# A change to a kernel

A Trainium2 kernel in raw Bass. Each change is traced through the code before it is run; then its result is given, and at the end why.

## The inputs

From the reference program:

~~~python
kernel_name = 'mk_audio_tower_d2_tok_audfeat256_r4_0ecc2e'
~~~

The reference program's inputs, by name, type and shape:

~~~text
x: float32 [8, 4, 750]
L0_tok_conv_w: float32 [9, 4, 4, 3]
L0_tok_conv_b: float32 [9, 4]
L0_tok_bn_gamma: float32 [9, 4]
L0_tok_bn_beta: float32 [9, 4]
L0_tok_bn_mean: float32 [9, 4]
L0_tok_bn_var: float32 [9, 4]
L0_tok_out_w: float32 [64, 4, 1]
L0_tok_out_b: float32 [64]
L0_attn_Q: float32 [8, 32, 64]
L0_attn_K: float32 [8, 32, 64]
L0_attn_VO: float32 [8, 64, 64]
L0_ffn_gate_w: float32 [64, 8]
L0_ffn_gate_b: float32 [8]
L0_ffn_w1: float32 [8, 64, 256]
L0_ffn_b1: float32 [8, 256]
L0_ffn_w2: float32 [8, 256, 64]
L0_ffn_b2: float32 [8, 64]
L1_attn_pos_phases: float32 [4096, 32]
L1_attn_window_deltas: float32 [5]
L1_attn_mc_w: float32 [64, 64]
L1_attn_mc_b: float32 [64]
L1_attn_hop_w1: float32 [96, 64]
L1_attn_hop_b1: float32 [64]
L1_attn_hop_w2: float32 [64, 132]
L1_attn_hop_b2: float32 [132]
L1_attn_cpe_w: float32 [64, 32]
L1_attn_cpe_b: float32 [32]
L1_attn_ve_w: float32 [64, 64]
L1_attn_ve_b: float32 [64]
L1_attn_kce_w: float32 [64, 64]
L1_attn_kce_b: float32 [64]
L1_attn_ksk_w1: float32 [128, 64]
L1_attn_ksk_b1: float32 [64]
L1_attn_ksk_w2: float32 [64, 32]
L1_attn_ksk_b2: float32 [32]
L1_attn_sg_w1: float32 [64, 32]
L1_attn_sg_b1: float32 [32]
L1_attn_sg_w2: float32 [32, 1]
L1_attn_sg_b2: float32 [1]
L1_attn_ln_g: float32 [64]
L1_attn_ln_b: float32 [64]
L1_attn_out_w: float32 [64, 64]
L1_attn_out_b: float32 [64]
L1_ffn_router_w1: float32 [64, 32]
L1_ffn_router_b1: float32 [32]
L1_ffn_router_w2: float32 [32, 6]
L1_ffn_router_b2: float32 [6]
L1_ffn_expert_w1: float32 [6, 64, 64]
L1_ffn_expert_b1: float32 [6, 64]
L1_ffn_expert_w2: float32 [6, 64, 64]
L1_ffn_expert_b2: float32 [6, 64]
L1_ffn_expert_w3: float32 [6, 64, 64]
L1_ffn_expert_b3: float32 [6, 64]
~~~

## The kernel

This version passes the check below. Parts that the changes do not touch are left out, as marked.

~~~python
from contextlib import ExitStack
import concourse.bass as bass
import numpy as np
from concourse import mybir
F32 = mybir.dt.float32
BF16 = mybir.dt.bfloat16
U32 = mybir.dt.uint32
ALU = mybir.AluOpType
ACT = mybir.ActivationFunctionType
AX = mybir.AxisListType.X
B, CIN, L, D = 8, 4, 750, 64
NP, NJ, R = 4, 6, 125
NT, NG = NP * NJ, NP * NJ * 2
HALF = L // 2
THIRD = L // 3
NB, KT = 9, 3
NS, SEG = 3, 250
# ... lines 18 to 24 left out
E1 = 6
# ... lines 26 to 28 left out
MAGIC = 12582912.0
C1 = 6.28125
# ... lines 31 to 39 stand in the diff
        def sb(name, shape, dt=F32):
            return ctx.enter_context(nc.sbuf_tensor(name, shape, dt))[tuple(slice(None) for _ in shape)]
# ... lines 42 to 45 left out
        H = sb("H", [R, NP, NJ, 2, D])
        XN = sb("XN", [R, NP, NJ, 2, D])
        XT = sb("XT", [128, NP * L])
        ident = sb("ident", [128, 128])
# ... lines 50 to 56 left out
        bias = sb("bias", [128, NBIAS])
        iota8 = sb("iota8", [R, 8])
# ... lines 59 to 65 left out
        W, at = {}, 0
# ... lines 67 to 75 left out
        ASIZE = 37660
        arena = sb("arena", [128, ASIZE])
        def view(at, shape, dt=F32, parts=128):
            n = int(np.prod(shape))
            w = n if dt != BF16 else (n + 1) // 2
            assert at + w <= ASIZE, (at, shape)
            v = arena[0:parts, at:at + w]
            if dt != F32:
                v = v.bitcast(dt)
            if len(shape) > 1:
                dims = [f"d{i}" for i in range(len(shape))]
                v = v.rearrange(f"p ({' '.join(dims)}) -> p {' '.join(dims)}", **dict(zip(dims[1:], shape[1:])))
            return v, at + w
        Fw, at = view(0, [NB * KT, 160], parts=96)
        Wout, at = view(at, [NS * B, D], parts=96)
        P4, at = view(at, [256], parts=4)
        W96, at = view(at, [256], parts=96)
        xc, at = view(at, [SEG], parts=96)
        xs, at = view(at, [SEG], parts=96)
        xr, at = view(at, [SEG], parts=96)
        bmask, at = view(at, [B], parts=96)
        m24, at = view(at, [NS * B], parts=96)
        R4, at = view(at, [96], parts=4)
        bn, at = view(at, [3, NB], parts=96)
        ppt, at = view(at, [NJ * R], parts=PP)
        outb, at = view(at, [D], parts=R)
        phases, at = view(at, [NJ * PP + WN], parts=R)
        ppx, at = view(at, [NJ, PP], parts=R)
        qload, at = view(at, [2, 2, 192])
        voload, at = view(at, [2, 4, D])
        early = [("hop1b", 128), ("kskb", 128), ("kcet", 128), ("kce", 64), ("kb1", 1), ("kceb", 1)]
        wearly, at = view(at, [sum(n for _, n in early)])
# ... lines 108 to 116 left out
        QH, at = view(0, [B, 2, L])
        KH, at = view(at, [B, 2, L])
        CT, at = view(at, [2, 4, L])
        PR, at = view(at, [4, 2, 2 * THIRD], parts=R)
        NS_, at = view(at, [3, THIRD], BF16)
        MX, at = view(at, [2, 2, 4], parts=R)
        M1, at = view(at, [2, 4], parts=R)
        MR, at = view(at, [2, 4], parts=R)
        NM, at = view(at, [2, 12], BF16, parts=R)
        MT, at = view(at, [2, 126], BF16, parts=12)
        RD, at = view(at, [2, 4], parts=R)
        OT, at = view(at, [8, D], parts=R)
        OC, at = view(at, [2, 8, D + 1], parts=R)
        RC, at = view(at, [2, 8], parts=R)
        OR, at = view(at, [D], parts=R)
        XSQ, at = view(at, [NJ, D], parts=R)
        lnb, at = view(at, [4, NJ], parts=R)
        LG, at = view(at, [NJ, E0], parts=R)
        LD, at = view(at, [NJ, E0], parts=R)
        EQ, at = view(at, [NJ, E0], parts=R)
        OH, at = view(at, [NJ, E0], parts=R)
        SO, at = view(at, [NJ + 1, E0], parts=R)
        PX, at = view(at, [NJ, E0], parts=R)
        r1, at = view(at, [9, NJ], parts=R)
        w1p, at = view(0, [4, F0])
        w2e, at = view(at, [E0, 2, D])
        XB, at = view(at, [4, 8, 128])
        XBT, at = view(at, [4, 2 * CH])
        HM, at = view(at, [2, 2, 2, 2 * CH])
        YT, at = view(at, [4, 2 * CH])
        msk = SQ[:, 0, :]
        mski = msk.bitcast(U32)
        assert at <= ASIZE - 3 * 768
        HG, at = view(0, [2 * L])
# ... lines 151 to 160 stand in the diff
        QF, at = view(at, [8, 2 * R])
        PT, at = view(at, [4, 4, PH, PP], parts=R)
        UV, at = view(at, [2, 4, PP], parts=R)
        UT, at = view(at, [2, 4, PP], parts=R)
        SM, at = view(at, [4, 2, 2, R], parts=R)
        ST, at = view(at, [2, NJ, 2, D])
        WS, at = view(at, [NG * PH], parts=R)
        WA, at = view(at, [3, NG * PH], parts=R)
        WE, at = view(at, [2 * NJ * PH, WN], parts=R)
        WX, at = view(at, [2 * NJ * PH, WN], parts=R)
        GA, at = view(at, [6, NG], parts=R)
# ... lines 172 to 192 stand in the diff
                S[n] = ctx.enter_context(nc.semaphore(n))
        sem(*[f"bank_full{i}" for i in range(8)], *[f"bank_free{i}" for i in range(8)])
# ... lines 195 to 201 left out
            "att_h", "rc_ready", "lnb_sum", "lnb_x", "lnb_ssq", "lnb_done", "onehot_sum", "pos_ready", "memory", "big_set", "dma_prep")
        sem("late_zero", "w_late", "big", "route_ld", "route_ex", "onehot", "slots", "scattered", "xb_loaded0", "xb_loaded1", "xb_loaded2", "xb_loaded3",
# ... lines 204 to 210 stand in the diff
        jobs = {}
        def take(pe, name):
            k = len(jobs)
            jobs[name] = k
            if k >= 8:
                pe.wait_ge(free[k % 8], k // 8)
            return bank[k % 8], full[k % 8]
        def filled(eng, name):
            k = jobs[name]
            eng.wait_ge(full[k % 8], k // 8 + 1)
            return bank[k % 8], free[k % 8]
        def emptied(eng, name):
            k = jobs[name]
            eng.wait_ge(free[k % 8], k // 8 + 1)
# ... lines 225 to 233 left out
        def over(ap, n, width):
            return ap.unsqueeze(2).to_broadcast([ap.shape[0], n, width])
        def rows(ap, n):
            return ap.unsqueeze(1).to_broadcast([ap.shape[0], n, ap.shape[1]])
        taps = []
        for i in range(NB):
            mm = [(2, 0, 0, SEG, 0)]
            for tap, shift in ((1, 2 ** i), (0, 2 ** (i + 1))):
                q, r = divmod(shift, SEG)
                if q < NS:
                    mm.append((tap, q, r, SEG, 0))
                if q + 1 < NS and r:
# ... lines 246 to 251 stand in the diff
                  ("cosines", 0), ("chunk", 0)]
        for x in range(NT + 14):
            p, k = divmod(x, NJ)
# ... lines 255 to 269 left out
            for p in range(NP):
                k = x - NJ * (p + 1) - 2
# ... lines 272 to 282 stand in the diff
                lns.append((2, b - 1))
            if b == 1:
                lns += [(1, 3), (1, 3 + NP)]
        lns.append((2, B - 1))
        ln_at = {x: k for k, x in enumerate(lns)}
        NQ = 12 * B
# ... lines 289 to 292 left out
            return b, u % 4, u // 4
# ... lines 294 to 304 stand in the diff
            return [("proj", p, g, qk, th) for qk in range(2) for th in range(2)]
        proj_at = {(0, 1 + i): job for i, job in enumerate(projections(0, 1))}
        for p in range(1, NP):
# ... lines 308 to 326 left out
        def side_jobs(x):
# ... lines 328 to 331 left out
            if b > 0:
# ... lines 333 to 338 left out
                if s >= 24 and s % 2 == 0:
                    found.append(("scatter", b - 1, (s - 24) // 2))
            return found
# ... lines 342 to 348 stand in the diff
                  ("weigh", b), ("pos", b), ("slots", b)] + [("scatter", b, j) for j in range(NJ)]
        order = before + [job for x in range(3 * NQ) for job in
# ... lines 351 to 361 left out
        wd = []
# ... lines 363 to 371 left out
        for a in range(2):
# ... lines 373 to 395 left out
            for at_, name, n in ((CVB + 128 * a, "mc_b", 64), (CVB + 128 * a + 64, "ve_b", 64),
                                 (KSB + 32 * a, "cpe_b", 32), (KSB + 64 + 32 * a, "ksk_b2", 32),
                                 (GTB + a, "sg_b2", 1), (AOB + 132 * a, "hop_b2", 132)):
                wd.append((bias[:, at_:at_ + n], t["L1_attn_" + name].partition_broadcast(128)))
# ... lines 400 to 406 stand in the diff
        prep.append((W["kce"][0:64, :], t["L1_attn_kce_w"]))
        prep.append((ppx[:, :, :], t["L1_attn_pos_phases"][0:L].rearrange("(j r) p -> r j p", r=R)))
        block = ctx.enter_context(nc.Block())
        @block.tensor
        def _(pe):
# ... lines 412 to 416 left out
            for i in range(NB):
# ... lines 418 to 434 left out
                if i == 5:
                    ps, done = take(pe, "kcet")
                    pe.transpose(ps[0:64, 0:64], W["kce"][0:64, :], ident[0:64, 0:64]).then_inc(done, 1)
# ... lines 438 to 674 left out
            def tokens(p, h):
# ... lines 676 to 679 left out
                for i in range(NJ * p + 3 * h, NJ * p + 3 * h + 3):
                    cols = slice(i * R, (i + 1) * R)
# ... lines 682 to 689 left out
            def gate_sums(p):
                pe.wait_ge(S["gate"], p + 1)
# ... lines 692 to 695 left out
            def features(x):
# ... lines 697 to 701 left out
                for a in range(2):
                    ps, done = take(pe, ("qf", x, a))
                    pe.transpose(ps[:, 0:R], QQ[:, g + a, :], ident[0:R, 0:R])
                    pe.transpose(ps[:, R:2 * R], FF[:, g + a, :], ident[0:R, 0:R]).then_inc(done, 1)
# ... lines 706 to 738 left out
            def product(p):
                for h in range(2):
                    emptied(pe, ("xt", 2, p, h))
                for h in range(2):
                    ps, done = take(pe, ("product", p, h))
                    for n in range(3):
                        c = p * L + (3 * h + n) * R
# ... lines 746 to 751 stand in the diff
                    transposes(x, xn_tile, event[2], S["lnx"] if x == 2 else S[f"normed{x}"])
# ... lines 753 to 762 left out
                elif kind == "retrieved":
# ... lines 764 to 817 stand in the diff
                sp.dma_start(xc[32 * s:32 * s + 32, :],
# ... lines 819 to 824 left out
            sp.dma_start(P4[:, OW:OW + D], t["L0_tok_out_w"].rearrange("v c o -> c (v o)")).then_inc(S["dma_conv"], 16)
            sp.dma_start(outb[:, :], t["L0_tok_out_b"].partition_broadcast(R)).then_inc(S["dma_conv"], 16)
            sp.wait_ge(S["zeroed"], 1)
# ... lines 828 to 831 left out
            sp.wait_ge(S["zeroed"], 2)
            for dst, src in prep:
                sp.dma_start(dst, src).then_inc(S["dma_prep"], 16)
            for dst, src in wd:
                sp.dma_start(dst, src).then_inc(S["dma_weights"], 16)
# ... lines 837 to 846 left out
            sp.wait_ge(S["st_done"], 6 * NQ)
            sp.dma_start(w1p[0:64], t["L0_ffn_w1"][0:4].rearrange("e d f -> d e f")).then_inc(S["w_late"], 16)
            sp.dma_start(w1p[64:128], t["L0_ffn_w1"][4:8].rearrange("e d f -> d e f")).then_inc(S["w_late"], 16)
            sp.dma_start(w2e.rearrange("f e h d -> f (e h) d"),
                         t["L0_ffn_w2"].rearrange("e (h f) d -> f (e h) d", h=2)).then_inc(S["w_late"], 16)
            sp.wait_ge(S["scattered"], 16 * NG)
# ... lines 853 to 856 left out
            for e in range(4):
                emptied(sp, ("yb", e, 0))
                emptied(sp, ("yb", e, 1))
                sp.dma_start(ybuf[2 * e * ROWS:2 * (e + 1) * ROWS].rearrange("(r c) d -> r (c d)", r=128),
                             XB[:, e].rearrange("r c x -> r (c x)")).then_inc(S["y_stored"], 16)
# ... lines 862 to 879 stand in the diff
            def link(ins):
                n_[0] += 1
                ins.then_inc(S["pool_chain"], 1)
                pool.wait_ge(S["pool_chain"], n_[0])
# ... lines 884 to 887 left out
            pool.affine_select(out=v, in_=v, compare_op=ALU.not_equal, fill=1.0, base=0,
                               pattern=[[0, NS * B], [-1, CIN]], channel_multiplier=1).then_inc(S["consts"], 1)
            masks = [bmask[32 * s:32 * s + 32, :] for s in range(NS)] + [m24]
            for v in masks:
                link(pool.affine_select(out=v, in_=v, compare_op=ALU.is_ge, fill=0.0, base=0,
                                        pattern=[[-CIN, v.shape[1]]], channel_multiplier=1))
                link(pool.affine_select(out=v, in_=v, compare_op=ALU.is_ge, fill=0.0, base=CIN - 1,
                                        pattern=[[CIN, v.shape[1]]], channel_multiplier=-1))
# ... lines 896 to 901 left out
            pool.affine_select(out=ident[:, :], in_=ident[:, :], compare_op=ALU.not_equal, fill=1.0, base=0,
                               pattern=[[-1, 128]], channel_multiplier=1).then_inc(S["consts"], 1)
            pool.affine_select(out=triu[:, :], in_=triu[:, :], compare_op=ALU.is_ge, fill=0.0, base=0,
                               pattern=[[1, 128]], channel_multiplier=-1)
# ... lines 906 to 913 left out
            pool.tensor_copy(identb[:, :], ident[:, :]).then_inc(S["consts"], 1)
            pool.iota(out=iota8[:, :], pattern=[[1, E0]], base=-E0, channel_multiplier=0,
                      allow_small_or_imprecise_dtypes=True).then_inc(S["consts"], 1)
# ... lines 917 to 919 left out
            for h2 in range(2):
                v = vox[:, :, 65 * h2 + 64:65 * h2 + 65]
                ins = pool.affine_select(out=v, in_=v, compare_op=ALU.not_equal, fill=1.0, base=-(63 + 64 * h2),
                                         pattern=[[0, 4], [0, 1]], channel_multiplier=1)
# ... lines 924 to 934 left out
            for p in range(2):
                for h in range(2):
                    pool.wait_ge(full[jobs[("xt", 0, p, h)] % 8], jobs[("xt", 0, p, h)] // 8 + 1)
                values_ready(p)
            for job in order:
                kind = job[0]
                if kind == "score" and job[2] == 5:
                    q = job[1]
                    pool.wait_ge(S["mx_ready"], q + 1)
                    if q >= 2:
                        pool.wait_ge(S["ring_full"], ring_at[("shift", q - 2)] + 1)
# ... lines 946 to 1007 left out
                elif kind == "scatter":
                    _, b, j = job
# ... lines 1010 to 1032 left out
            pool.iota(out=pos1, pattern=[[1, L]], base=1, channel_multiplier=0,
                      allow_small_or_imprecise_dtypes=True).then_inc(S["pos"], 1)
# ... lines 1035 to 1041 left out
            def chunk(q):
# ... lines 1043 to 1063 left out
                pool.tensor_tensor(v, v, over(GA[:, 0, 4 * q:4 * q + 4], 4, D), ALU.mult).then_inc(S["ff"], 1)
            for event in events:
# ... lines 1066 to 1077 left out
                elif kind == "normalize" and x == 2:
# ... lines 1079 to 1081 left out
                    pool.tensor_tensor(pairs(XN, p), pairs(XN, p), rows(bias[0:R, LNB:LNB + D], 12), ALU.add)\
                        .then_inc(S["lnx"], 1)
# ... lines 1084 to 1092 stand in the diff
                ps, done = filled(act, ("conv", i))
                if i == 0:
                    act.wait_ge(S["w96"], 1)
                act.activation(xr, ps[0:96, 0:SEG], ACT.Relu, bias=W96[:, PAR + i:PAR + i + 1]).then_inc(done, 1)
                if i == 4:
                    for qk in range(2):
                        for a in range(2):
                            ps, done = filled(act, ("qkp", qk, a))
                            act.wait_ge(S["zeroed"], 2)
                            act.activation(qkp[:, a, qk, :], ps[:, 0:256], ACT.Copy).then_inc(done, 1)
                if i == 5:
                    ps, done = filled(act, "kcet")
                    act.activation(W["kcet"][0:64, 0:64], ps[0:64, 0:64], ACT.Copy)
                    act.activation(W["kcet"][0:64, 64:128], ps[0:64, 0:64], ACT.Copy).then_inc(done, 1)
                    ps2, done2 = filled(act, "kb")
                    act.activation(W["kb"], ps2[:, 0:1], ACT.Identity, bias=W["kb1"]).then_inc(done2, 1)
# ... lines 1109 to 1143 left out
            def projected(job):
                _, p, g, qk, th, a = job
# ... lines 1146 to 1164 left out
            def copied(job):
                _, b, j, h = job
# ... lines 1167 to 1197 left out
            for kind, e in ffn_order:
                if kind == "h1":
                    for fh in range(2):
                        for nn in range(2):
                            ps, done = filled(act, ("h1", e, 0, fh, nn))
                            act.activation(HM[:, e % 2, 0, fh, nn * CH:(nn + 1) * CH], ps[:, 0:CH], ACT.Relu,
                                           bias=W["b1"][:, 2 * e + fh:2 * e + fh + 1]).then_inc(done, 1)
                elif kind == "y":
                    for nn in range(2):
                        ps, done = filled(act, ("y", e, nn))
                        act.activation(YT[:, e, nn * CH:(nn + 1) * CH], ps[:, 0:CH], ACT.Identity,
                                       bias=W["b2"][:, e:e + 1]).then_inc(done, 1)
                else:
                    copy_out(("yb", e, 0), XB[0:RW, e, 0:4, :].rearrange("r c d -> r (c d)"))
            def hidden(p):
                for th in range(2):
# ... lines 1214 to 1216 left out
                    for name, dst, b_, w in (("sg", SG, W["sgb1"], 64), ("ksk", KG, W["kb"], 128)):
                        ps, done = filled(act, (name, p, th))
                        act.activation(dst[0:w, own], ps[0:w, 0:HALF], ACT.Gelu, bias=b_[0:w, :]).then_inc(done, 1)
            def squash(p):
# ... lines 1221 to 1227 left out
                act.activation(GA[:, 0, g], GA[:, 1, g], ACT.Sigmoid).then_inc(S["gate"], 1)
            def window(p):
                act.wait_ge(S["warg"], p + 1)
                act.activation(WE, WE, ACT.Exp).then_inc(S["wexp"], 1)
# ... lines 1232 to 1235 left out
            def cosines(p):
# ... lines 1237 to 1239 left out
                for i, x in enumerate(phases_of(p, TC, TK)):
                    act.wait_ge(S["absd"], 2 * p + i + 1)
                    act.activation(x, x, ACT.Sin, bias=halfpi[0:R, :], scale=-PI).then_inc(S["cosines"], 1)
# ... lines 1243 to 1256 left out
            def feature_tiles(x):
                for a in range(2):
                    ps, done = filled(act, ("qf", x, a))
                    if x >= 4:
                        k = jobs[("ret", x - 4)]
                        act.wait_ge(full[k % 8], k // 8 + 1)
                    act.activation(QF[:, (2 * x + a) % 8, :], ps[:, 0:2 * R], ACT.Copy).then_inc(done, 1)
            def retrieved_out(x):
                p, j = divmod(x, NJ)
                ps, done = filled(act, ("ret", x))
# ... lines 1267 to 1272 stand in the diff
                    squares(x, event[2], xn_flat(event[2]))
# ... lines 1274 to 1287 left out
                elif kind == "features":
# ... lines 1289 to 1318 stand in the diff
            def link(ins):
                n_[0] += 1
                ins.then_inc(S["dve_chain"], 1)
                dve.wait_ge(S["dve_chain"], n_[0])
# ... lines 1323 to 1341 left out
            dve.sem_inc(S["w96"], 1)
            dve.sem_inc(done96, 1)
            for i in range(NB):
# ... lines 1345 to 1358 left out
                if i == 6:
                    x0, x1 = phases, trig[:, 0, :]
# ... lines 1361 to 1367 left out
                    dve.scalar_tensor_tensor(x1, x0, -1.0, x0, ALU.mult, ALU.max).then_inc(S["trig_r"], 1)
# ... lines 1369 to 1377 left out
            dve.wait_ge(free[k % 8], k // 8 + 1)
# ... lines 1379 to 1570 left out
            def chunk(q):
# ... lines 1572 to 1583 left out
                dve.reduce_sum(UV[:, 1], PT[:, 2].rearrange("r g h p -> r g p h"), AX).then_inc(S["uv"], 1)
# ... lines 1585 to 1598 left out
            def masked(x):
                p, j = divmod(x, NJ)
                for k2 in range(2):
                    ps, done = filled(dve, ("sm", x, k2))
                    if x >= 4 and k2 == 0:
                        k = jobs[("ret", x - 4)]
                        dve.wait_ge(full[k % 8], k // 8 + 1)
                    dve.tensor_tensor(SM[:, x % 4, k2], ps[0:R, 0:2 * R].rearrange("r (a c) -> r a c", a=2), mask,
                                      ALU.mult).then_inc(done, 1)
                if j < NJ - 1:
                    ps, done = filled(dve, ("state", x))
                    for c in range(2):
# ... lines 1611 to 1615 left out
                            ins = dve.tensor_tensor(ST[r, p % 2, j + 1], ST[r, p % 2, j], delta, ALU.add)
# ... lines 1617 to 1622 stand in the diff
                    routed(x)
# ... lines 1624 to 1647 left out
                elif kind == "centre":
# ... lines 1649 to 1651 left out
                    for h in range(2 if x == 3 else 0):
                        emptied(dve, ("product", p, h))
# ... lines 1654 to 1707 stand in the diff
        'L1_attn_pos_phases', 'L1_attn_window_deltas', 'L1_attn_mc_w', 'L1_attn_mc_b', 'L1_attn_hop_w1',
# ... lines 1709 to 1727 left out
~~~

## The check

Each version is built for the chip and then run in the instruction-level simulator with its race detector on. The run must end, and the outputs must be finite and agree with the reference within bounds. A version can fail by a data race, a semaphore race, a deadlock, NaN or inf, wrong values, a read of memory that it has not written, or a refusal by the build. The simulator fills memory that was never written with NaN and refuses most reads of bytes that still belong to an earlier tile. The race detector takes semaphore waits and drains, with what follows from them, as order. Queue order serves between TensorE's matmuls and transposes, except in the row-tile case below; on another engine it does not order a compute instruction's write after an earlier compute instruction's read, whatever the distance. It also counts as data races, when nothing orders them, two engines on one PSUM bank and 32-partition quadrant, reads included; two matmuls from different row tiles of one tiling mode into one bank and quadrant; and two Pool instructions in which different Q7 cores both read or both write the same 16 partitions, the cores being counted from each operand's start partition. A wait on an engine's compute instruction covers its earlier compute instructions. Most reads of SBUF or PSUM bytes last written under another tensor's name are refused, padding included.

## Change 1, to the kernel above

~~~diff
--- before.py
+++ after.py
@@ -31,9 +31,9 @@
 C2 = 0.0019350051879882812
 C3 = 2 * np.pi - C1 - C2
 RS = 1.0 / np.sqrt(float(PP))
-GB, CVB, KSB, GTB, AOB, LNG, LNB, OB, RB2, EB3, WD = (
-    0, 8, 264, 392, 394, 658, 722, 786, 850, 856, 1240)
-NBIAS = 1245
+GB, CVB, KSB, GTB, AOB, LNG, LNB, OB, RB2, WD = (
+    0, 8, 264, 392, 394, 658, 722, 786, 850, 856)
+NBIAS = 861
 def build(nc, t, out):
     with ExitStack() as ctx:
         ctx.enter_context(nc.allow_non_contiguous_dma(reason="small weights are laid out on their way in"))
@@ -151,10 +151,15 @@
         KG, at = view(at, [2 * L])
         SG, at = view(at, [2 * L])
         CX, at = view(at, [2 * L])
+        CV1 = at + NJ * 256
         CV, at = view(at, [3 * NJ, 2, 2, D], parts=R)
+        TC1 = at + 2 * NJ * 128
         TC, at = view(at, [6 * NJ, PH, PP], parts=R)
+        TK1 = at + NJ * 128
         TK, at = view(at, [3 * NJ, 2, 2, PP], parts=R)
+        SC1 = at + 2 * NJ * 128
         SC, at = view(at, [6 * NJ, PH, PP], parts=R)
+        SK1 = at + NJ * 128
         SK, at = view(at, [3 * NJ, 2, 2, PP], parts=R)
         QQ = TC.rearrange("r g h p -> r g (h p)")
         FF = SC.rearrange("r g h p -> r g (h p)")
@@ -172,21 +177,25 @@
         hdl, at = view(at, [WN], parts=R)
         pos1, at = view(at, [L])
         assert at <= ASIZE - 3 * 768, at
-        e1w, at = view(0, [2, 3, 128])
+        H2 = [arena[:, at_ + n * HALF:at_ + n * HALF + HALF] for at_ in (CV1, TC1, SC1) for n in range(4)]
+        H1 = [arena[:, at_ + n * HALF:at_ + n * HALF + HALF] for at_ in (TK1, SK1) for n in range(2)]
+        GT, _ = view(CV1 + NJ * 256, [2, L])
+        H2R = [arena[:, TC1 + 2 * NJ * 128 + n * HALF:TC1 + 2 * NJ * 128 + n * HALF + HALF] for n in range(4)]
+        e1w, at = view(0, [3, 128])
         e2w, at = view(at, [3, 128])
-        e3w, at = view(at, [3, 128])
-        RH, at = view(at, [NP * L])
-        H1, at = view(at, [4, HALF])
-        H2, at = view(at, [3, NP * L])
-        GL, at = view(at, [NG, E1], parts=R)
-        GE, at = view(at, [NG, E1], parts=R)
-        GO, at = view(at, [NG, E1], parts=R)
-        GC, at = view(at, [NG, E1], parts=R)
-        GW, at = view(at, [NG, E1], parts=R)
-        g1, at = view(at, [8, NG], parts=R)
-        YO, at = view(at, [2, 6, D], parts=R)
-        YR, at = view(at, [2, D], parts=R)
-        assert at <= ASIZE - 3 * 768, at
+        e3w, at = view(at, [3, D])
+        SEL, at = view(at, [3, 2, D])
+        ramp, at = view(at, [6])
+        b3r, at = view(at, [D])
+        GP, at = view(at, [2, 2 * NJ, 2, 32], parts=R)
+        RH, at = view(at, [2, L])
+        GL, at = view(at, [2 * NJ, E1], parts=R)
+        GE, at = view(at, [2 * NJ, E1], parts=R)
+        GO, at = view(at, [2 * NJ, E1], parts=R)
+        GC, at = view(at, [2 * NJ, E1], parts=R)
+        GW, at = view(at, [2 * NJ, E1], parts=R)
+        g1, at = view(at, [8, 2 * NJ], parts=R)
+        assert at <= 4 * 2 * L, at
         S = {}
         def sem(*names):
             for n in names:
@@ -204,7 +213,7 @@
             "y_stored", "gathered0", "gathered1", "gathered2", "gathered3",
             "pos", "cx", "hop_act", "tanh", "width", "gate", "warg", "wexp", "wab", "gc", "rg", "sines", "absd",
             "cosines", "prod", "vsum", "uv", "qf_ready", "ff", "state", "h_pre", "lnx",
-            "route1", "route1_ex", "h4", "stored")
+            "route1", "route1_ex", "route1_pad", "select", "stored")
         gathered = [S["gathered0"], S["gathered1"], S["gathered2"], S["gathered3"]]
         full = [S[f"bank_full{i}"] for i in range(8)]
         free = [S[f"bank_free{i}"] for i in range(8)]
@@ -246,6 +255,38 @@
                     mm.append((tap, q + 1, 0, r, SEG - r))
             taps.append(mm)
         mx, im, pos, sums, kept, sl, sx, tx, sy = (r1[:, i, :] for i in range(9))
+        ROOM, EARLY, PER = 16, True, 2
+        steps1 = [(p, th, ep) for p in range(NP) for th in range(2) for ep in range(3)]
+        head1 = [(kind, p) for p in range(NP) for kind in ("router", "logit", "gates")]
+        body1 = [("step", k) for k in range(len(steps1) + 2)]
+        given = []
+        def ffn_events(x):
+            heads = 0
+            while head1 and heads < (1 if x is not None else 2):
+                kind, p = head1[0]
+                if x is not None and x <= NJ * (p + 1) + 13:
+                    break
+                events.append(head1.pop(0))
+                given.append((kind, p, x))
+                heads += 1
+            done = 0
+            while body1 and (x is None or done < PER):
+                k = body1[0][1]
+                p = steps1[min(k, len(steps1) - 1)][0]
+                now = [g for g in given if g[0:2] == ("gates", p)]
+                if x is not None and (not now or now[0][2] == x):
+                    break
+                if x is None and not now:
+                    while ("gates", p) in head1:
+                        kind, n = head1[0]
+                        events.append(head1.pop(0))
+                        given.append((kind, n, None))
+                events.append(body1.pop(0))
+                done += 1
+                if x is None and head1 and k % 2 == 1:
+                    kind, n = head1[0]
+                    events.append(head1.pop(0))
+                    given.append((kind, n, None))
         events = [("gathered", 0), ("centre", 1, 0), ("variance", 1, 0), ("gathered", 1), ("centre", 1, 1),
                   ("transpose", 1, 0), ("mean", 0), ("variance", 1, 1), ("hidden", 0), ("tokens", 0, 0),
                   ("tokens", 0, 1), ("transpose", 1, 1), ("widths", 0), ("sines", 0), ("mean", 1), ("weights", 0),
@@ -272,11 +313,13 @@
                 if 0 <= k <= 11 and k not in (3, 9, 10):
                     events.append((("centre", "variance", "normalize", "", "transpose", "product",
                                     "centre", "variance", "normalize", "", "", "transpose")[k], 2 + k // 6, p))
-            if x == 3 * NJ:
+            if x == ROOM:
                 events.append(("room", 0))
+            if EARLY:
+                ffn_events(x)
+        ffn_events(None)
         ffn_order = [("h1", 0), ("h1", 1), ("y", 0), ("h1", 2), ("y", 1), ("yb", 0), ("h1", 3), ("y", 2), ("yb", 1),
                      ("y", 3), ("yb", 2), ("yb", 3)]
-        units1 = [(a, p, th, ep) for a in range(2) for p in range(NP) for th in range(2) for ep in range(3)]
         lns = [(1, 2), (1, 2 + NP)]
         for b in range(B):
             if b:
@@ -294,11 +337,11 @@
         def units_for(b, th):
             return 12 * b + (8 + 2 * th if b == 0 else 4 + 4 * th)
         def max_step(k):
-            return (k - 3) // 2 if k < 15 else k - 9
+            return (k - 6) // 2 if k < 12 else k - 9
         max_at = {}
-        for k in range(3, 3 * NQ):
+        for k in range(6, 3 * NQ):
             max_at.setdefault(max_step(k), []).append((k // 3, k % 3))
-        shift_at = {min(max_step(3 * q + 2) + 2, 3 * q - 1): q for q in range(1, NQ)}
+        shift_at = {min(max_step(3 * q + 2) + 2, 3 * q - 1) if q > 1 else 0: q for q in range(1, NQ)}
         def maxima(x):
             return [("score", q, 2 * tile + h2) for q, tile in max_at.get(x, []) for h2 in range(2)]
         def projections(p, g):
@@ -342,7 +385,8 @@
         def adds(x):
             return [("sum", *out_at[x - 1])] if x - 1 in out_at else []
         before = [job + (a,) for job in projections(0, 0) for a in range(2)]
-        before += [("score", 0, i) for i in range(6)] + [("shift", 0)]
+        before += [("score", 0, i) for i in range(6)] + [("score", 1, i) for i in range(4)] + [("shift", 0)]
+        before += [("score", 1, i) for i in range(4, 6)]
         b = B - 1
         after = [("out", b, j, h) for j in range(4, NJ) for h in range(2)]
         after += [("ln_mean", 2, b), ("ln_std", 2, b), ("xt", 2, b, 0), ("xt", 2, b, 1), ("logits", b), ("choose", b),
@@ -400,7 +444,6 @@
         for at_, name, n in ((GB, "L0_ffn_gate_b", 8), (LNG, "L1_attn_ln_g", 64), (LNB, "L1_attn_ln_b", 64),
                              (OB, "L1_attn_out_b", 64), (RB2, "L1_ffn_router_b2", 6)):
             wd.append((bias[:, at_:at_ + n], t[name].partition_broadcast(128)))
-        wd.append((bias[:, EB3:EB3 + 384], t["L1_ffn_expert_b3"].rearrange("e d -> (e d)").partition_broadcast(128)))
         wd.append((W["b1"][:, :], t["L0_ffn_b1"].rearrange("e (h f) -> f (e h)", h=2)))
         prep.append((bias[:, WD:WD + WN], t["L1_attn_window_deltas"].partition_broadcast(128)))
         prep.append((W["kceb"][0:64, :], t["L1_attn_kce_b"].unsqueeze(1)))
@@ -746,6 +789,72 @@
                         last = pe.matmul(ps[0:R, n * 128:(n + 1) * 128], XT[:, c:c + R], W["outw"],
                                          start=True, stop=True)
                     last.then_inc(done, 1)
+            def router(p):
+                if p == 0:
+                    pe.wait_ge(S["w_late"], 16 * 11)
+                for th in range(2):
+                    emptied(pe, ("xt", 3, p, th))
+                for th in range(2):
+                    cols = slice(p * L + th * HALF, p * L + (th + 1) * HALF)
+                    ps, done = take(pe, ("rh", p, th))
+                    pe.matmul(ps[0:64, 0:HALF], W["rw1"], XT[:, cols], start=True, stop=True).then_inc(done, 1)
+            def logit(p):
+                for th in range(2):
+                    emptied(pe, ("rh", p, th))
+                ps, done = take(pe, ("lg", p))
+                for j in range(NJ):
+                    last = pe.matmul(ps[0:R, 12 * j:12 * j + 12], RH[0:64, p % 2, j * R:(j + 1) * R], W["rw2"][0:64, :],
+                                     start=True, stop=True)
+                last.then_inc(done, 1)
+            def gates(p):
+                if p == 0:
+                    pe.wait_ge(S["select"], 1)
+                pe.wait_ge(S["route1_pad"], p + 1)
+                for th in range(2):
+                    ps, done = take(pe, ("gt", p, th))
+                    for n in range(3):
+                        j = 3 * th + n
+                        last = pe.transpose(ps[:, n * R:(n + 1) * R],
+                                            GP[:, p % 2, 2 * j:2 * j + 2].rearrange("r a q c -> r (a q c)"),
+                                            ident[0:R, 0:R])
+                    last.then_inc(done, 1)
+            def layer1(k):
+                p, th, ep = steps1[k]
+                cols = slice(p * L + th * HALF, p * L + (th + 1) * HALF)
+                for a in range(2):
+                    r = slice(64 * a, 64 * a + 64)
+                    ps, done = take(pe, ("l1", k, a))
+                    pe.matmul(ps[:, 0:HALF], e1w[r, ep, :], XT[r, cols], start=True, stop=True,
+                              tile_position=(64 * a, 0)).then_inc(done, 1)
+            def layer2(k):
+                p, th, ep = steps1[k]
+                emptied(pe, ("gt", p, th))
+                for a in range(2):
+                    r = slice(64 * a + 32 * (k % 2), 64 * a + 32 * (k % 2) + 32)
+                    ps, done = take(pe, ("gate", k, a))
+                    pe.matmul(ps[:, 0:HALF], SEL[r, ep].rearrange("r e d -> r (e d)"),
+                              GT[r, p % 2, th * HALF:(th + 1) * HALF], start=True, stop=True,
+                              tile_position=(64 * a + 32 * (k % 2), 0)).then_inc(done, 1)
+                for a in range(2):
+                    emptied(pe, ("l1", k, a))
+                    ps, done = take(pe, ("l2", k, a))
+                    pe.matmul(ps[:, 0:HALF], e2w[:, ep, :], H1[(2 * k + a) % 4], start=True, stop=True)\
+                        .then_inc(done, 1)
+            def layer3(n):
+                p, th = divmod(n, 2)
+                for a in range(2):
+                    r = slice(64 * a, 64 * a + 32)
+                    for ep in range(3):
+                        emptied(pe, ("gate", 3 * n + ep, a))
+                    ps, done = take(pe, ("l3", n, a))
+                    for m in range(3):
+                        o = ps[0:R, m * D:(m + 1) * D]
+                        pe.matmul(o, GT[r, p % 2, (3 * th + m) * R:(3 * th + m + 1) * R], b3r[r, :],
+                                  start=True, stop=False, tile_position=(64 * a, 0))
+                        for ep in range(3):
+                            last = pe.matmul(o, H2[6 * (n % 2) + 2 * ep + a][:, m * R:(m + 1) * R], e3w[:, ep, :],
+                                             start=False, stop=(ep == 2))
+                    last.then_inc(done, 1)
             for event in events:
                 kind, x = event[0:2]
                 if kind == "transpose":
@@ -764,54 +873,19 @@
                     retrieved(x)
                 elif kind == "product":
                     product(event[2])
-            pe.wait_ge(S["w_late"], 16 * 9)
-            for p in range(NP):
-                emptied(pe, ("xt", 3, p, 0))
-                emptied(pe, ("xt", 3, p, 1))
-                for th in range(2):
-                    cols = slice(p * L + th * HALF, p * L + (th + 1) * HALF)
-                    ps, done = take(pe, ("rh", p, th))
-                    pe.matmul(ps[0:64, 0:HALF], W["rw1"], XT[:, cols], start=True, stop=True).then_inc(done, 1)
-            for p in range(NP):
-                emptied(pe, ("rh", p, 0))
-                emptied(pe, ("rh", p, 1))
-            ps, done = take(pe, "logits1")
-            for i in range(NT):
-                last = pe.matmul(ps[0:R, 12 * i:12 * i + 12], RH[0:64, i * R:(i + 1) * R], W["rw2"][0:64, :],
-                                 start=True, stop=True)
-            last.then_inc(done, 1)
-            units = units1
-            def layer1(x):
-                a, p, th, ep = units[x]
-                ps, done = take(pe, ("l1", x))
-                pe.matmul(ps[:, 0:HALF], e1w[:, a, ep, :], XT[:, p * L + th * HALF:p * L + (th + 1) * HALF],
-                          start=True, stop=True).then_inc(done, 1)
-            def layer2(x):
-                a, p, th, ep = units[x]
-                emptied(pe, ("l1", x))
-                ps, done = take(pe, ("l2", x))
-                pe.matmul(ps[:, 0:HALF], e2w[:, ep, :], H1[:, x % 4, :], start=True, stop=True).then_inc(done, 1)
-            def layer3(a, p, th):
-                x0 = 3 * ((a * NP + p) * 2 + th)
-                for ep in range(3):
-                    emptied(pe, ("l2", x0 + ep))
-                for n in range(3):
-                    j = 3 * th + n
-                    ps, done = take(pe, ("l3", a, p, j))
-                    for ep in range(3):
-                        last = pe.matmul(ps[0:R, ep * 128:(ep + 1) * 128],
-                                         H2[:, ep, p * L + j * R:p * L + (j + 1) * R], e3w[:, ep, :],
-                                         start=True, stop=True)
-                    last.then_inc(done, 1)
-            NX = len(units)
-            for x in range(NX + 1):
-                if x < NX:
-                    layer1(x)
-                if x:
-                    layer2(x - 1)
-                    if x >= 6 and x % 3 == 0:
-                        layer3(*units[x - 6][0:3])
-            layer3(*units[NX - 3][0:3])
+                elif kind == "router":
+                    router(x)
+                elif kind == "logit":
+                    logit(x)
+                elif kind == "gates":
+                    gates(x)
+                elif kind == "step":
+                    if x < len(steps1):
+                        layer1(x)
+                    if 1 <= x <= len(steps1):
+                        layer2(x - 1)
+                    if x >= 4 and x % 3 == 1:
+                        layer3(x // 3 - 1)
         @block.sync
         def _(sp):
             for s in range(NS):
@@ -862,18 +936,19 @@
             sp.wait_ge(S["late_zero"], 1)
             for a in range(2):
                 r = slice(64 * a, 64 * a + 64)
-                w1, w2, w3 = (t["L1_ffn_expert_w" + str(n)].rearrange("(ep e) d h -> e d ep h", e=2)
-                              for n in (1, 2, 3))
-                sp.dma_start(e1w[r, a].rearrange("d ep (e h) -> d (ep e) h", e=2),
+                w2, w3 = (t["L1_ffn_expert_w" + str(n)].rearrange("(ep e) d h -> e d ep h", e=2) for n in (2, 3))
+                sp.dma_start(e1w[r].rearrange("d ep (e h) -> d (ep e) h", e=2),
                              t["L1_ffn_expert_w1"].rearrange("e d h -> d e h")).then_inc(S["w_late"], 16)
                 sp.dma_start(e2w[r, :, 64 * a:64 * a + 64], w2[a]).then_inc(S["w_late"], 16)
-                sp.dma_start(e3w[r, :, 64 * a:64 * a + 64], w3[a]).then_inc(S["w_late"], 16)
-            for a in range(2):
-                for p in range(NP):
-                    sp.wait_ge(S["h4"], NJ * (a * NP + p + 1))
-                    sp.dma_start(out[p + 4 * a].rearrange("(j r) d -> r j d", r=R), H[:, p, :, a, :])\
-                        .then_inc(S["stored"], 16)
-            sp.wait_ge(S["stored"], 16 * B)
+                sp.dma_start(e3w[r], w3[a]).then_inc(S["w_late"], 16)
+                sp.dma_start(b3r[64 * a:64 * a + E1, :], t["L1_ffn_expert_b3"]).then_inc(S["w_late"], 16)
+            for n in range(2 * NP):
+                p, th = divmod(n, 2)
+                for a in range(2):
+                    emptied(sp, ("l3", n, a))
+                    sp.dma_start(out[p + 4 * a].rearrange("(j r) d -> r j d", r=R)[:, 3 * th:3 * th + 3],
+                                 H[:, p, 3 * th:3 * th + 3, a, :]).then_inc(S["stored"], 16)
+            sp.wait_ge(S["stored"], 16 * 4 * NP)
         @block.gpsimd
         def _(pool):
             n_ = [0]
@@ -1084,9 +1159,15 @@
                 elif kind == "room":
                     k = jobs[("ao", NT - 1)]
                     pool.wait_ge(full[k % 8], k // 8 + 1)
-                    pool.memset(e1w, 0.0)
-                    pool.memset(e2w, 0.0)
-                    pool.memset(e3w, 0.0).then_inc(S["late_zero"], 1)
+                    pool.memset(b3r, 0.0)
+                    pool.memset(e2w, 0.0).then_inc(S["late_zero"], 1)
+                    pool.memset(GP, 0.0)
+                    for n in range(4):
+                        last = pool.iota(out=ramp[32 * n:32 * n + 32, :], pattern=[[1, 6]], base=0,
+                                         channel_multiplier=-1, allow_small_or_imprecise_dtypes=True)
+                    link(last)
+                    pool.tensor_scalar(SEL.rearrange("r p e d -> r (p e) d"), over(ramp, 6, D), 0.0, None,
+                                       ALU.is_equal).then_inc(S["select"], 1)
         @block.scalar
         def _(act):
             for i in range(NB):
@@ -1267,6 +1348,48 @@
                 act.wait_ge(S["h_pre"], p + 1)
                 act.activation(XN[:, p, j].rearrange("r a d -> r (a d)"), ps[0:R, 0:128], ACT.Copy)\
                    .then_inc(done, 1)
+            def router_hidden(p):
+                for th in range(2):
+                    ps, done = filled(act, ("rh", p, th))
+                    if p >= 2:
+                        k = jobs[("lg", p - 2)]
+                        act.wait_ge(full[k % 8], k // 8 + 1)
+                    act.activation(RH[0:64, p % 2, th * HALF:(th + 1) * HALF], ps[0:64, 0:HALF], ACT.Relu,
+                                   bias=W["rb1"][0:64, :]).then_inc(done, 1)
+            def softmaxes(p):
+                act.wait_ge(S["route1"], 3 * p + 1)
+                act.activation(GE, GE, ACT.Exp).then_inc(S["route1_ex"], 1)
+                act.wait_ge(S["route1"], 3 * p + 2)
+                act.activation(g1[:, 3, :], g1[:, 2, :], ACT.Exp).then_inc(S["route1_ex"], 1)
+                act.wait_ge(S["route1"], 3 * p + 3)
+                act.activation(g1[:, 5, :], g1[:, 4, :], ACT.Exp).then_inc(S["route1_ex"], 1)
+                if p == 0:
+                    i = jobs[("ret", 3 * NJ - 1)]
+                    act.wait_ge(full[i % 8], i // 8 + 1)
+                for th in range(2):
+                    ps, done = filled(act, ("gt", p, th))
+                    if p >= 2:
+                        for a in range(2):
+                            k = jobs[("l3", 2 * (p - 2) + 1, a)]
+                            act.wait_ge(full[k % 8], k // 8 + 1)
+                    act.activation(GT[:, p % 2, th * HALF:(th + 1) * HALF], ps[:, 0:HALF], ACT.Copy).then_inc(done, 1)
+            def hidden1(k):
+                ep = steps1[k][2]
+                for a in range(2):
+                    ps, done = filled(act, ("l1", k, a))
+                    if k >= 2:
+                        n = jobs[("l2", k - 2, a)]
+                        act.wait_ge(full[n % 8], n // 8 + 1)
+                    act.activation(H1[(2 * k + a) % 4], ps[:, 0:HALF], ACT.Relu, bias=W["e1b"][:, ep:ep + 1])\
+                       .then_inc(done, 1)
+            def hidden2(k):
+                ep = steps1[k][2]
+                for a in range(2):
+                    ps, done = filled(act, ("l2", k, a))
+                    if k >= 2:
+                        emptied(act, ("gate", k - 2, a))
+                    act.activation(H2R[(2 * k + a) % 4], ps[:, 0:HALF], ACT.Relu, bias=W["e2b"][:, ep:ep + 1])\
+                       .then_inc(done, 1)
             for event in events:
                 kind, x = event[0:2]
                 if kind == "centre":
@@ -1289,30 +1412,15 @@
                     feature_tiles(x)
                 elif kind == "retrieved":
                     retrieved_out(x)
-            for p in range(NP):
-                for th in range(2):
-                    name = ("rh", p, th)
-                    ps, done = filled(act, name)
-                    act.activation(RH[0:64, p * L + th * HALF:p * L + (th + 1) * HALF], ps[0:64, 0:HALF], ACT.Relu,
-                                   bias=W["rb1"][0:64, :]).then_inc(done, 1)
-            act.wait_ge(S["route1"], 1)
-            act.activation(GE, GE, ACT.Exp).then_inc(S["route1_ex"], 1)
-            act.wait_ge(S["route1"], 2)
-            act.activation(g1[:, 3, :], g1[:, 2, :], ACT.Exp).then_inc(S["route1_ex"], 1)
-            act.wait_ge(S["route1"], 3)
-            act.activation(g1[:, 5, :], g1[:, 4, :], ACT.Exp).then_inc(S["route1_ex"], 1)
-            def hidden_out(layer, x):
-                a, p, th, ep = units1[x]
-                name = (f"l{layer}", x)
-                dst = H1[:, x % 4, :] if layer == 1 else H2[:, ep, p * L + th * HALF:p * L + (th + 1) * HALF]
-                b_ = (W["e1b"] if layer == 1 else W["e2b"])[:, ep:ep + 1]
-                ps, done = filled(act, name)
-                act.activation(dst, ps[:, 0:HALF], ACT.Relu, bias=b_).then_inc(done, 1)
-            for x in range(len(units1) + 1):
-                if x < len(units1):
-                    hidden_out(1, x)
-                if x:
-                    hidden_out(2, x - 1)
+                elif kind == "router":
+                    router_hidden(x)
+                elif kind == "gates":
+                    softmaxes(x)
+                elif kind == "step":
+                    if x < len(steps1):
+                        hidden1(x)
+                    if 1 <= x <= len(steps1):
+                        hidden2(x - 1)
         @block.vector
         def _(dve):
             n_ = [0]
@@ -1617,6 +1725,64 @@
                         ins.then_inc(S["state"], 1)
                     dve.wait_ge(S["state"], 2 * (p * (NJ - 1) + j + 1))
                     dve.sem_inc(done, 1)
+            def route(p):
+                ng = 2 * NJ
+                ps, done = filled(dve, ("lg", p))
+                link(dve.tensor_tensor(GL, ps[0:R, 0:ng * E1].rearrange("r (g e) -> r g e", e=E1),
+                                       rows(bias[0:R, RB2:RB2 + E1], ng), ALU.add))
+                dve.sem_inc(done, 1)
+                m1, i1, d2, x2, ww, w1_, m2, t2 = (g1[:, i, :] for i in range(8))
+                i6 = rows(iota8[:, 0:E1], ng)
+                link(dve.reduce_max(m1, GL, AX))
+                dve.tensor_tensor(GE, GL, over(m1, ng, E1), ALU.subtract).then_inc(S["route1"], 1)
+                link(dve.tensor_tensor(GC, GL, over(m1, ng, E1), ALU.is_equal))
+                link(dve.tensor_tensor(GC, GC, i6, ALU.mult))
+                link(dve.tensor_reduce(i1, GC, AX, ALU.min))
+                link(dve.tensor_tensor(GO, i6, over(i1, ng, E1), ALU.is_equal))
+                link(dve.scalar_tensor_tensor(GC, GO, -3.0e38, GL, ALU.mult, ALU.add))
+                link(dve.reduce_max(m2, GC, AX))
+                dve.tensor_tensor(d2, m2, m1, ALU.subtract).then_inc(S["route1"], 1)
+                link(dve.tensor_tensor(GC, GC, over(m2, ng, E1), ALU.is_equal))
+                link(dve.tensor_tensor(GC, GC, i6, ALU.mult))
+                link(dve.tensor_reduce(i1, GC, AX, ALU.min))
+                link(dve.tensor_tensor(GW, i6, over(i1, ng, E1), ALU.is_equal))
+                dve.wait_ge(S["route1_ex"], 3 * p + 2)
+                link(dve.reduce_sum(t2, GE, AX))
+                link(dve.reciprocal(t2, t2))
+                link(dve.tensor_scalar(x2, x2, 1.0, None, ALU.subtract))
+                dve.tensor_tensor(ww, x2, t2, ALU.mult).then_inc(S["route1"], 1)
+                dve.wait_ge(S["route1_ex"], 3 * p + 3)
+                link(dve.tensor_scalar(t2, w1_, 1.0, None, ALU.add))
+                link(dve.reciprocal(t2, t2))
+                link(dve.tensor_tensor(w1_, w1_, t2, ALU.mult))
+                dve.tensor_tensor(GO, GO, over(t2, ng, E1), ALU.mult)
+                link(dve.tensor_tensor(GW, GW, over(w1_, ng, E1), ALU.mult))
+                link(dve.tensor_tensor(GW, GW, GO, ALU.add))
+                if p >= 2:
+                    k = jobs[("gt", p - 2, 1)]
+                    dve.wait_ge(full[k % 8], k // 8 + 1)
+                dve.tensor_copy(GP[:, p % 2, :, :, 0:E1], GW.unsqueeze(2).to_broadcast([R, ng, 2, E1]))\
+                   .then_inc(S["route1_pad"], 1)
+            def gated(k):
+                n, ep = divmod(k, 3)
+                if k == 0:
+                    i = jobs[("ret", 2 * NJ - 1)]
+                    dve.wait_ge(full[i % 8], i // 8 + 1)
+                for a in range(2):
+                    emptied(dve, ("l2", k, a))
+                    g, done = filled(dve, ("gate", k, a))
+                    if n >= 2:
+                        i = jobs[("l3", n - 2, a)]
+                        dve.wait_ge(full[i % 8], i // 8 + 1)
+                    dve.tensor_tensor(H2[6 * (n % 2) + 2 * ep + a], H2R[(2 * k + a) % 4], g[:, 0:HALF], ALU.mult)\
+                       .then_inc(done, 1)
+            def added(n):
+                p, th = divmod(n, 2)
+                for a in range(2):
+                    ps, done = filled(dve, ("l3", n, a))
+                    v = H[:, p, 3 * th:3 * th + 3, a, :]
+                    dve.tensor_tensor(v, v, ps[0:R, 0:3 * D].rearrange("r (j d) -> r j d", d=D), ALU.add)\
+                       .then_inc(done, 1)
             for event in events:
                 kind, x = event[0:2]
                 if kind == "gathered":
@@ -1654,54 +1820,13 @@
                     centre(x, p, pairs(XN if x == 2 else H, p), pairs(XN, p))
                 elif kind == "variance":
                     variance(x, event[2])
-            ps, done = filled(dve, "logits1")
-            link(dve.tensor_tensor(GL, ps[0:R, 0:NG * E1].rearrange("r (g e) -> r g e", e=E1),
-                                   rows(bias[0:R, RB2:RB2 + E1], NG), ALU.add))
-            dve.sem_inc(done, 1)
-            m1, i1, d2, x2, ww, w1_, m2, t2 = (g1[:, i, :] for i in range(8))
-            i6 = rows(iota8[:, 0:E1], NG)
-            link(dve.reduce_max(m1, GL, AX))
-            dve.tensor_tensor(GE, GL, over(m1, NG, E1), ALU.subtract).then_inc(S["route1"], 1)
-            link(dve.tensor_tensor(GC, GL, over(m1, NG, E1), ALU.is_equal))
-            link(dve.tensor_tensor(GC, GC, i6, ALU.mult))
-            link(dve.tensor_reduce(i1, GC, AX, ALU.min))
-            link(dve.tensor_tensor(GO, i6, over(i1, NG, E1), ALU.is_equal))
-            link(dve.scalar_tensor_tensor(GC, GO, -3.0e38, GL, ALU.mult, ALU.add))
-            link(dve.reduce_max(m2, GC, AX))
-            dve.tensor_tensor(d2, m2, m1, ALU.subtract).then_inc(S["route1"], 1)
-            link(dve.tensor_tensor(GC, GC, over(m2, NG, E1), ALU.is_equal))
-            link(dve.tensor_tensor(GC, GC, i6, ALU.mult))
-            link(dve.tensor_reduce(i1, GC, AX, ALU.min))
-            link(dve.tensor_tensor(GW, i6, over(i1, NG, E1), ALU.is_equal))
-            dve.wait_ge(S["route1_ex"], 2)
-            link(dve.reduce_sum(t2, GE, AX))
-            link(dve.reciprocal(t2, t2))
-            link(dve.tensor_scalar(x2, x2, 1.0, None, ALU.subtract))
-            dve.tensor_tensor(ww, x2, t2, ALU.mult).then_inc(S["route1"], 1)
-            dve.wait_ge(S["route1_ex"], 3)
-            link(dve.tensor_scalar(t2, w1_, 1.0, None, ALU.add))
-            link(dve.reciprocal(t2, t2))
-            link(dve.tensor_tensor(w1_, w1_, t2, ALU.mult))
-            dve.tensor_tensor(GO, GO, over(t2, NG, E1), ALU.mult)
-            link(dve.tensor_tensor(GW, GW, over(w1_, NG, E1), ALU.mult))
-            link(dve.tensor_tensor(GW, GW, GO, ALU.add))
-            x = 0
-            for a in range(2):
-                for p in range(NP):
-                    for j in range(NJ):
-                        ps, done = filled(dve, ("l3", a, p, j))
-                        k = jobs[("l3", a, p, j)]
-                        yo = YO[:, x % 2]
-                        dve.tensor_tensor(yo, ps[0:R, 0:384].rearrange("r (e d) -> r e d", e=E1),
-                                          bias[0:R, EB3:EB3 + 384].rearrange("r (e d) -> r e d", e=E1), ALU.add)\
-                           .then_inc(done, 1)
-                        dve.wait_ge(free[k % 8], k // 8 + 1)
-                        g = (p * NJ + j) * 2 + a
-                        link(dve.tensor_tensor(yo, yo, over(GW[:, g, :], E1, D), ALU.mult))
-                        link(dve.reduce_sum(YR[:, x % 2, :], yo.rearrange("r e d -> r d e"), AX))
-                        dve.tensor_tensor(H[:, p, j, a, :], H[:, p, j, a, :], YR[:, x % 2, :], ALU.add)\
-                           .then_inc(S["h4"], 1)
-                        x += 1
+                elif kind == "gates":
+                    route(x)
+                elif kind == "step":
+                    if 1 <= x <= len(steps1):
+                        gated(x - 1)
+                    if x >= 4 and x % 3 == 1:
+                        added(x // 3 - 1)
 _INS = ['x', 'L0_tok_conv_w', 'L0_tok_conv_b', 'L0_tok_bn_gamma', 'L0_tok_bn_beta', 'L0_tok_bn_mean',
         'L0_tok_bn_var', 'L0_tok_out_w', 'L0_tok_out_b', 'L0_attn_Q', 'L0_attn_K', 'L0_attn_VO',
         'L0_ffn_gate_w', 'L0_ffn_gate_b', 'L0_ffn_w1', 'L0_ffn_b1', 'L0_ffn_w2', 'L0_ffn_b2',
~~~

### Trace

1. Hunks in order.
- `EB3` and its bias DMA go; `WD` 856, `NBIAS` 861.
- `CV1`, `TC1`, `TK1`, `SC1`, `SK1` mark offsets; `H2`, `H1`, `GT`, `H2R` alias the pair-1 and pair-2 parts of CV/TC/TK/SC/SK.
- `e1w`..`g1` are re-laid from arena offset 0, with new `SEL`, `ramp`, `b3r`, `GP`.
- Semaphores: `h4` out; `route1_pad`, `select` in.
- `ffn_events` interleaves router/logit/gates/step events; "room" moves from x=18 to x=16.
- `max_step`, `max_at`, `shift_at`, `before` reschedule the scores of q=1 to q=4.
- PE: new `router`, `logit`, `gates`, `layer1..3`; banks come from `take`.
- SP: weight DMAs with `b3r`; stores per half.
- Pool "room": memsets, four iotas, `SEL`.
- ACT: `router_hidden`, `softmaxes`, `hidden1`, `hidden2`.
- DVE: `route`, `gated`, `added`.

2. Space. From offset 0: 384+384+192+384+6+64+1536+1500+360+96 = 4906 words, under `4 * 2 * L` = 6000, so inside HG, KG, SG, CX. `H2`: 4·375 = 1500 ≤ 1536 in each slot. `H1`: 750 ≤ 768 (PP·4 = 128). `GT`: 1500 words in CV's third slot of 1536. All are views of `arena`, so the name rule raises nothing.

3. `w_late`: 3 earlier DMAs plus 2×4 = 11, matching `16 * 11`. Earlier waits at `16 * 3` precede `late_zero`, which gates the new DMAs. `stored`: 8·2 = 16 DMAs = `4 * NP`.

4. Score schedule. `max_step(6..11)` = 0,0,1,1,2,2; k=12 gives 3. q=2 is scored at x = 0,0,1 and q=3 at 1,2,2. q=1 is now in `before`. `shift_at`: q=1→0, q=2→min(3,5)=3, q=3→4, q=4→7; no key collides. Score (1,5) follows shift 0, and score (2,5) at x=1 waits on shift 0, which is earlier. MX has two slots, and the guards for the write of MX for q=2 are left out.

5. Events. Line 3 for p is transposed at k=11, x = 6(p+1)+13 = 19 for p=0. Heads: router 20, logit 21, gates 22; steps 0..5 at x=23..25. For p=1: router 26, logit 27, gates 28. The loop ends at x=37, and router(3) needs x>37, so it falls to `ffn_events(None)`: router, logit, then gates before step 18. Steps for p=2 (12..17) run at x=35..37. All steps 0..25 are emitted; `layer3(n)` runs at steps 4,7,…,25 for n = 0..7. "room" at 16 precedes gates(0) at 22.

6. Bank cycles: can a `take` wait on a bank freed by a later job? Step with layer3 takes l1×2, gate×2, l2×2, l3×2 = 8 banks; each take waits on a job of an earlier step or event. `gated(k)` frees gate after `emptied(("l2",k,a))`, which ACT supplies after `emptied(("gate",k-2,a))`, an older job. `layer3(n)` at step 3n+4 waits for gate 3n+2, issued at step 3n+3. ("gt",p) is freed in `softmaxes` after `route(p)`; for p≥2 it waits for ("l3",2(p-2)+1). For p=2 that is n=1 at step 7 (x=29), before gates(2) at 34. For p=3 it is n=3 at step 13. No cycle turns up.

7. Row tiles on PE. `layer1` and the gate matmuls use one bank per job, so each row tile has its own. In `layer3`, the b3 matmul has K=32, M=125 at `tile_position=(64a,0)`. It writes bank `ps` for m = 0,1,2, with K=128 matmuls between into the same bank. The 32-row matmuls of one job all share one row tile, and the full-array ones are another tiling mode. The check counts only different row tiles of one mode, so this is not counted. Bank reuse between jobs passes through `free`.

8. PSUM written-bits in `layer3`. `start=True` at m=1 clears the bank's bits after m=0's group has finished accumulating; the Trainium skill page "PSUM — Partial Sum Buffer" states that only bits are cleared and data stays. Columns of m=0 survive.

9. Values. `ramp[32n+q, i]` = 1+... pattern [1,6], base 0, multiplier −1 gives i − q if the channel counts from the slice's first partition; the Trainium skill does not say. The masks at partitions 32s in the passing code use the same per-slice form for three slices, which only works with a relative channel. Then `SEL[r,(ep e),d]` = 1 where q = 2ep+e. Logit groups g = 2j+a; the transpose of `GP[:, p%2, 2j:2j+2]` yields partition 64a+32q+c. The gate matmul gives partition 64e+d the weight of expert 2ep+e, matching the H2R layout. `b3r` rows 64a..64a+5 hold b3, the rest zero; GP columns 6..31 are zero. The sum is Σ gate·(h2·w3 + b3), as before.

10. Pool block. `memset(b3r)` precedes `memset(e2w).then_inc(late_zero)`, which covers it. `e1w` and `e3w` are now written in full by the two halves' DMAs. `link(last)` orders the iotas before `tensor_scalar`. The four iotas are different instructions starting at partitions 0, 32, 64, 96. Counting cores from each start partition, all use cores 0 and 1 but on different partitions, so no 16 partitions are shared between them. `memset(b3r)` and `memset(GP)` start at partition 0, where partitions 32–47 belong to core 2, and no wait separates them from the iota on partitions 32–63, where core 0 writes them. The bytes differ, though (`ramp` is its own range), and the rule can only be read as about the same memory. With the wide reading any two sliced Pool operands would clash. The later read of `ramp` is behind `link`.

11. Who orders `pool.memset(GP, 0.0)` before DVE's `tensor_copy(GP[:, p % 2, :, :, 0:E1], …)` in `route(0)`? The memset comes after the `late_zero` increment, so `late_zero` does not cover it. Only `pool_chain` and `select`, or later Pool increments, do. `select` is waited on by PE in `gates(0)`. `route(0)` waits on ("lg",0), taken at x=21, before `gates(0)`. Indirect cover: any Pool increment after x=16 that DVE or PE waits on before x=22. Normalize(2,p) is at k=2, x = 6(p+1)+4 = 16 or 22 (p=1, p=2); the x=16 one is appended before "room". `chunk(q)` increments `ff` on Pool; NG=48 gives 12 chunks, two per six x, and PE's `features` reads FF. If chunks still run at x=17..21, `ff` orders the memset. "room" waits for ("ao", 23), so the front stages end by x=16, and feature and ret events lag (("ret",17) is needed at x=22). The chunk schedule and its waits are left out, so this stays open.

12. Alias reuse. `gated(0)` waits ("ret",11) before H2; `softmaxes(0)` waits ("ret",17) before GT, which also precedes ACT's writes to H1 and H2R. H2R[k] rewrite waits for gate k−2, freed by its reader. H1 waits ("l2",k−2) full. GL..g1 and RH are written after router, behind `w_late` and hence `late_zero`. GE rewrite in route(p+1) follows `route1_ex` waits and links. H writes in `added` follow ("xt",3,p) through the PE chain.

13. Weighing. Counts, banks and values close. The riskiest accesses are the GP memset against DVE's write, with no printed direct wait, and the rescheduled scores with unseen guards. Pool's later chunk and normalize increments probably cover the first. Neither fault is shown, so the forecast is a pass, with a data race the next likeliest.

Verdict before the run: it passes the check (chance of passing: 57 in 100).

### Result

The version failed with a data race.

~~~text
RaceCondition: Serialization hazard (Pool instruction with Q7 core 2 writing SBUF partitions 32-47 then Pool instruction with Q7 core 0 writing SBUF partitions 32-47): the earlier instruction is Pool instruction #1162 and engine Pool is only synchronized with Pool instructions through #1158 when the current instruction issues; two Q7 cores both reading, or both writing, the same 16 SBUF partitions at the same time can corrupt data and hang the Pool engine (seen on trn2 hardware). Make the Pool engine wait for the earlier instruction's completion before it issues the current one.
Earlier instruction:
I-11816 :  PL Memset out=[dt.float32@arena_set+1414:[[37660, 125], [1, 1536]]] mode=Const constant=0 
Current instruction:
I-11818 :  PL Iota out=[dt.float32@arena_set+1206464:[[37660, 32], [1, 6]]] pattern=[[1, 6]] base=0 channel_multiplier=-1 
~~~

## Trying a fix

Step 10 names this pair but wrongly asks for shared bytes: Memset #1162, `GP` on 125 partitions from 0, gives core 2 partitions 32–47; I-11818, `ramp` from partition 32, gives them core 0. Pool must wait before the iotas. Putting `GP` before `late_zero` also settles step 11.

~~~diff
--- before.py
+++ after.py
@@ -1161,6 +1161,7 @@
                     pool.wait_ge(full[k % 8], k // 8 + 1)
                     pool.memset(b3r, 0.0)
+                    pool.memset(GP, 0.0)
                     pool.memset(e2w, 0.0).then_inc(S["late_zero"], 1)
-                    pool.memset(GP, 0.0)
+                    pool.wait_ge(S["late_zero"], 1)
                     for n in range(4):
                         last = pool.iota(out=ramp[32 * n:32 * n + 32, :], pattern=[[1, 6]], base=0,
~~~

The Pool wait on `late_zero` covers all three memsets before any iota issues, and the iotas take disjoint partitions. The chain `late_zero`, `w_late`, router, ("lg", 0) now also orders the `GP` memset before DVE's copy. No count or space changes, and the wait depends only on Pool's own memset. The main risk is a second fault the first one hid, in the rescheduled scores or the reused arena slots whose guards are partly left out. Chance of passing: 77 in 100.

The patched version passed the check.

The pass confirms the completion wait: Pool now waits for its three memsets before an iota issues, which cures the reported pair; the patched version was not run on a chip. The move is part of that cure: at its old place the `GP` memset came after the one that increments `late_zero`, so a wait on `late_zero` would not have covered it. No run shows a race at step 11's place. The move also makes SP's DMAs behind `late_zero` wait for the `GP` memset.

## Why change 1 failed

The check's text decides: two Pool instructions in which different Q7 cores write the same 16 partitions need a completion wait, whatever the bytes. The old "room" block had only memsets of whole tiles from partition 0, and the sliced `masks` selects were each wrapped in `link`. The Trainium skill page "GPSIMD Engine Reference" agrees that consecutive Pool instructions are no barrier between cores; the message reports corruption and hangs on trn2.

The trace in hindsight. Step 10 dismissed the pair with "The bytes differ, though … the rule can only be read as about the same memory." That was assumed: the check speaks of "the same 16 partitions" and names no bytes. It was also false that under the wide reading "any two sliced Pool operands would clash": the four iotas share no 16 partitions, as the same step had said. The `link` around every select in the `masks` loop fits the wide reading, but does not prove it, since those selects also rewrite their mask in place.

Step 9's relative channel holds: counted from partition 0, the second select's 3 + 4i − c would be negative all through the `bmask` slices at 32 and 64, which would then be all zero whatever they held before.

Step 11's "two per six x" is not shown: 12 chunks for the 24 tiles make three per six. Its suspicion, the `GP` memset against DVE's copy in `route(0)`, is not what the message reports. In the patched version printed lines order the two, from `late_zero` through the weight DMAs, `w_late` and PE's ("lg", 0). Before the patch they were likely ordered through left-out lines, which no printed run shows.

To carry over. When a change brings together two Pool compute instructions whose operands start at different partitions, in either order, map cores to 16-partition groups from each start partition. Check for a completion wait wherever different cores both write or both read one group, even when the bytes differ.
